# Pacing of the indirect row gathers that GpSimd issues for the second layer's near-edge bursts

A Trainium2 kernel in raw Bass, reviewed for correctness before it was run.

## The reference

~~~python
import numpy as np
import jax
import jax.numpy as jnp
def _softmax(x, axis=-1):
    return jax.nn.softmax(x, axis=axis)
def _gelu(x):
    return jax.nn.gelu(x, approximate=True)
def _silu(x):
    return jax.nn.silu(x)
def _sigmoid(x):
    return jax.nn.sigmoid(x)
def _layernorm(x, axis=-1, eps=1e-05):
    m = jnp.mean(x, axis=axis, keepdims=True)
    v = jnp.var(x, axis=axis, keepdims=True)
    return (x - m) / jnp.sqrt(v + eps)
def _scatter_add(tgt, idx, src, axis=0):
    return tgt.at[idx].add(src)
def _segment_sum(src, seg, n):
    return jax.ops.segment_sum(src, seg, n)
kernel_name = 'mk_gnn_preln_d2_gnn_r8_53ac95'
def setup_inputs(seed: int=0):
    np.random.seed(seed)
    _w = jnp.asarray
    def _rec_inputs():
        import jax
        import jax.numpy as jnp
        _gk = jax.random.key(seed)
        x = -0.0003713 + 1 * jax.random.normal(jax.random.fold_in(_gk, 1), (6250, 256), jnp.float32)
        _s = jax.random.randint(jax.random.fold_in(_gk, 2), (100000,), 0, 6250, jnp.int32)
        _d = jax.random.randint(jax.random.fold_in(_gk, 3), (100000,), 0, 6250, jnp.int32)
        _loop = jnp.arange(6250, dtype=jnp.int32)
        src = jnp.concatenate([_s, _d, _loop])
        dst = jnp.concatenate([_d, _s, _loop])
        _o = jnp.argsort(dst, stable=True)
        src = src[_o]
        dst = dst[_o]
        edge_attr_64 = 0.000189758 + 1.00013 * jax.random.normal(jax.random.fold_in(_gk, 12), (206250, 64), jnp.float32)
        return (x, src, dst, edge_attr_64)
    x, src, dst, edge_attr_64 = _rec_inputs()
    def _L0_gnn_setup():
        import jax, jax.numpy as jnp
        import numpy as np
        N_NODES = 6250
        N_EDGES = 100000
        NODE_DIM = 256
        EDGE_DIM = 64
        HIDDEN = 512
        OUT_DIM = 256
        key = jax.random.key(seed)
        ks = jax.random.split(key, 6)
        node_features = jax.random.normal(ks[0], (N_NODES, NODE_DIM), dtype=jnp.float32)
        edge_index = jax.random.randint(ks[1], (2, N_EDGES), 0, N_NODES, dtype=jnp.int64)
        edge_features = jax.random.normal(ks[2], (N_EDGES, EDGE_DIM), dtype=jnp.float32)
        in_dim = EDGE_DIM + NODE_DIM
        W1 = jax.random.normal(ks[3], (in_dim, HIDDEN), dtype=jnp.float32) * (1.0 / np.sqrt(in_dim))
        b1 = jnp.zeros((HIDDEN,), dtype=jnp.float32)
        W2 = jax.random.normal(ks[4], (HIDDEN, OUT_DIM), dtype=jnp.float32) * (1.0 / np.sqrt(HIDDEN))
        b2 = jnp.zeros((OUT_DIM,), dtype=jnp.float32)
        return {'node_features': node_features, 'edge_index': edge_index, 'edge_features': edge_features, 'W1': W1, 'b1': b1, 'W2': W2, 'b2': b2}
    _L0_gnn_all = _L0_gnn_setup()
    _L0_gnn_in = {k: v for k, v in _L0_gnn_all.items() if k in ('W1', 'b1', 'W2', 'b2')}
    del _L0_gnn_all
    def _L1_gnn_setup():
        import jax, jax.numpy as jnp
        import numpy as np
        N_NODES = 12500
        N_EDGES = 200000
        D_IN = 256
        D_OUT = 256
        key = jax.random.key(seed)
        k1, k2, k3, k4, k5 = jax.random.split(key, 5)
        feat = jax.random.normal(k1, (N_NODES, D_IN), dtype=jnp.float32)
        src = jax.random.randint(k2, (N_EDGES,), 0, N_NODES, dtype=jnp.int32)
        dst = jax.random.randint(k3, (N_EDGES,), 0, N_NODES, dtype=jnp.int32)
        gain = float(np.sqrt(2.0))
        limit = gain * float(np.sqrt(6.0 / (D_IN + D_OUT)))
        w_neigh = jax.random.uniform(k4, (D_OUT, D_IN), minval=-limit, maxval=limit, dtype=jnp.float32)
        w_self = jax.random.uniform(k5, (D_OUT, D_IN), minval=-limit, maxval=limit, dtype=jnp.float32)
        b_self = jnp.zeros((D_OUT,), dtype=jnp.float32)
        return {'feat': feat, 'src': src, 'dst': dst, 'w_neigh': w_neigh, 'w_self': w_self, 'b_self': b_self}
    _L1_gnn_all = _L1_gnn_setup()
    _L1_gnn_in = {k: v for k, v in _L1_gnn_all.items() if k in ('w_neigh', 'w_self', 'b_self')}
    del _L1_gnn_all
    return {'x': x, 'src': src, 'dst': dst, 'edge_attr_64': edge_attr_64, 'L0_gnn_W1': _L0_gnn_in['W1'], 'L0_gnn_b1': _L0_gnn_in['b1'], 'L0_gnn_W2': _L0_gnn_in['W2'], 'L0_gnn_b2': _L0_gnn_in['b2'], 'L1_gnn_w_neigh': _L1_gnn_in['w_neigh'], 'L1_gnn_w_self': _L1_gnn_in['w_self'], 'L1_gnn_b_self': _L1_gnn_in['b_self']}
def reference(x, src, dst, edge_attr_64, L0_gnn_W1, L0_gnn_b1, L0_gnn_W2, L0_gnn_b2, L1_gnn_w_neigh, L1_gnn_w_self, L1_gnn_b_self):
    import jax
    import jax.numpy as jnp
    def _L0_gnn_ref(node_features, edge_index, edge_features, W1, b1, W2, b2):
        import jax, jax.numpy as jnp
        import numpy as np
        N_NODES = 6250
        N_EDGES = 100000
        NODE_DIM = 256
        EDGE_DIM = 64
        HIDDEN = 512
        OUT_DIM = 256
        tgt = edge_index[1]
        agg = jax.ops.segment_sum(edge_features, tgt, num_segments=N_NODES)
        counts = jax.ops.segment_sum(jnp.ones((edge_features.shape[0],), edge_features.dtype), tgt, num_segments=N_NODES)
        agg = agg / jnp.maximum(counts, 1.0)[:, None]
        combined = jnp.concatenate([agg, node_features], axis=1)
        h = jax.nn.relu(combined @ W1 + b1)
        out = h @ W2 + b2
        return out
    def _L1_gnn_ref(feat, src, dst, w_neigh, w_self, b_self):
        import jax, jax.numpy as jnp
        import numpy as np
        N_NODES = 12500
        N_EDGES = 200000
        D_IN = 256
        D_OUT = 256
        n = feat.shape[0]
        summed = jax.ops.segment_sum(feat[src], dst, num_segments=n)
        deg = jax.ops.segment_sum(jnp.ones_like(dst, dtype=feat.dtype), dst, num_segments=n)
        h_neigh_raw = summed / jnp.maximum(deg, 1.0)[:, None]
        h_neigh = h_neigh_raw @ w_neigh.T
        rst = feat @ w_self.T + b_self + h_neigh
        return rst
    edge_index = jnp.stack([src, dst])
    h = jnp.maximum(_layernorm(x, axis=-1), 0.0)
    x = x + _L0_gnn_ref(h, edge_index, edge_attr_64, L0_gnn_W1, L0_gnn_b1, L0_gnn_W2, L0_gnn_b2)
    h = jnp.maximum(_layernorm(x, axis=-1), 0.0)
    x = x + _L1_gnn_ref(h, src, dst, L1_gnn_w_neigh, L1_gnn_w_self, L1_gnn_b_self)
    return x
_drawn_inputs = setup_inputs
def setup_inputs(seed=0):
    import zlib
    import numpy as np
    out = dict(_drawn_inputs(seed))
    spreads = {'L0_gnn_b1': (0.0, 0.1), 'L0_gnn_b2': (0.0, 0.1), 'L1_gnn_b_self': (0.0, 0.1)}
    factors = {}
    for name, (base, spread) in spreads.items():
        noise = np.random.default_rng([zlib.crc32(name.encode()), seed]).standard_normal(out[name].shape)
        drawn = base * np.exp(spread * noise) if base else spread * noise
        out[name] = jnp.asarray(drawn.astype(out[name].dtype))
    for name, factor in factors.items():
        out[name] = (out[name] * factor).astype(out[name].dtype)
    return out
~~~

## The kernel before

This version passed the check below.

Parts that the change does not touch are left out, as marked.

~~~python
from contextlib import ExitStack
import numpy as np
import concourse.bass as bass
from concourse import mybir
from concourse.alu_op_type import AluOpType as ALU
ACT = mybir.ActivationFunctionType
AX = mybir.AxisListType
F32 = mybir.dt.float32
F16 = mybir.dt.float16
BF16 = mybir.dt.bfloat16
I32 = mybir.dt.int32
U32 = mybir.dt.uint32
P = 128
def gnn_kernel(nc, x, src, dst, edges, w1, b1, w2, b2, wneighT, wselfT, bself, out):
    N, D = x.shape
    E, FE = edges.shape
    HID = w1.shape[1]
    DH = D // P
    HB = HID // P
    CH = 8
    GE = CH * P
    G = -(-E // GE)
    GF = G - 1
    REPEATED = GF * GE - (E - GE)
    G0 = min(G, P)
    G1 = G - G0
    T = 2 * (-(-N // (2 * P)))
    NP = T * P
    TF = N // P
    REST = N - TF * P
    TN = TF + 1
    U = T // 2
    WIN = 48
    NW = -(-N // WIN)
    SLOTS = 6
    PARTS = 3
    FULL = G // SLOTS
    TAIL = G - FULL * SLOTS
    LAG = PARTS - 1
    H0 = 7, 7 + U
    XL = 8
    XPARTS = TF // XL
    SPAN = 3
    BODIES = (FULL - H0[0]) // SPAN
    REMAIN = G - (H0[0] + BODIES * SPAN) * SLOTS
    BESIDE = BODIES
    NEED = -(-4 * P // (SPAN * SLOTS))
    LIMIT = NEED, 4 * P - NEED * SLOTS * H0[0]
    NM = 2 * P
    SL = P
    CB = NP // 2 // P
    CT = P // 2
    KEYS = 2 * TN
    SC = 8
    ST = CT // SC
    BC = SC // 2
    KB = 7
    GB = 4
    DB = CB - GB
    DT = 2 * DB
    GT = TN - DT
    NK = DB // KB
    CYCLE = 6
    GW = 32
    GC = 10
    GR = 2 * (P // GW) * GC
    GHALF = GC * (P // GW) // 2
    BURSTS = 2 * GT
    KEY0 = U // 2 - 3
    NOKEY = 1024.0
    SCALE = 2048.0
    EPS = 1e-5
    assert 0 < TAIL < SLOTS and G1 < P and FULL > H0[1] and U % SPAN == 1 and U % 2 == 1
    assert TF % XL == 0 and XPARTS < H0[0] and FE == 64 and NP >= N + WIN and 2 * P >= NEED * LAG
    assert DT == CYCLE * GT and T == TN + 1 and DB % KB == 0 and CB == U and BC * KEYS <= 512
    assert KEY0 == BESIDE + 1 and NK == 3 and E < 2 ** 24 and GR <= P and GB * GR <= 512
    ctx = ExitStack()
    with ctx:
        def sb(name, shape, dt):
            return ctx.enter_context(nc.sbuf_tensor(name, shape, dt))
        def sem(name):
            return ctx.enter_context(nc.semaphore(name))
        def sems(name, n=2):
            return [sem(f"{name}{q}") for q in range(n)]
        table = nc.dram_tensor("h1_table", (NP, 2 * D), F16).ap()
# ... lines 86 to 96 left out
        invT = sb("invT", [P, T], F32)
        wide = sb("wide", [P, 5 * HID + 2 * GB * SL + max(G * CH, GHALF * D - 5 * HID - 2 * GB * SL, 2 * KB * SL)], F32)
        relT = wide[:, 5 * HID + 2 * GB * SL:5 * HID + 2 * GB * SL + G * CH].rearrange("p (g c) -> p g c", c=CH)
        base = sb("base", [1, G], I32)
# ... lines 101 to 108 left out
        gidxf = wide[:, 5 * HID:5 * HID + 2 * GB * SL].rearrange("p (k b s) -> p k b s", k=2, b=GB)
        near = wide[:, 0:GHALF * D].bitcast(F16).rearrange("p (k d) -> p k d", d=2 * D)
        wns = sb("wns", [P, DH, D], F32)
        wss = sb("wss", [P, DH, D], F32)
# ... lines 113 to 165 left out
        neigh16 = more[:, :, :].rearrange("p a s -> p (a s)")
        onenear = neigh16[:, 0:GHALF * GW].rearrange("p (k w) -> p k w", w=GW)
        nearkey = neigh16[:, KB * SL:KB * SL + GB * GR]
        nearsrc = aggn[:, :, :].rearrange("p q n -> p (q n)").bitcast(U32)[:, 0:GB * GR]
# ... lines 170 to 191 left out
        cpl = [ctx.enter_context(nc.psum_tensor(f"couples{n}", [P, 2, 512], F32)) for n in range(2)]
        bank = [cpl[0][:, 0, :], cpl[0][:, 1, :], cpl[1][:, 0, :], cpl[1][:, 1, :]]
        bank16 = bank[1].bitcast(F16)
        bank += [ctx.enter_context(nc.psum_tensor(f"bank{n}", [P, 512], F32))[:, :] for n in range(4, 8)]
# ... lines 196 to 244 left out
        s_one = sem("s_one")
        s_cplp = sem("s_cplp")
        s_adj = sem("s_adj")
        s_dense = sem("s_dense")
# ... lines 249 to 253 left out
        s_nearsrc = sem("s_nearsrc")
        s_rows = sem("s_rows")
        s_onenear = sem("s_onenear")
        s_burst = sem("s_burst")
# ... lines 258 to 318 left out
        def tile_of(v, t):
            return v[:, bass.ds(t, 1), :].rearrange("p a d -> p (a d)")
        block = ctx.enter_context(nc.Block())
        @block.sync
        def _(sp):
            load_index_table(sp, rawi, s_raw, dst)
            def load(i, q, rows_of=None):
                if later(i):
                    sp.wait_ge(s_esum[q], i)
                sp.dma_start(edg[:, q, :, :].rearrange("p c f -> p (c f)"),
                             edge_rows(SLOTS * i + q) if rows_of is None else rows_of).then_inc(s_edges[q], 16)
            for q in range(SLOTS):
                load(0, q)
            with nc.allow_non_contiguous_dma(reason="one index of each group"):
                sp.dma_start(base[0:1, 0:GF], dst[0:GF * GE].rearrange("(g j) -> j g", g=GF)[0:1, :]).then_inc(s_base, 16)
            sp.dma_start(base[0:1, GF:G], dst[E - GE:E - GE + 1].rearrange("(a b) -> a b", a=1)).then_inc(s_base, 16)
            def load_x(part):
                t = part * XL
                sp.dma_start(xr[:, t:t + XL, :],
                             x[t * P:(t + XL) * P, :].rearrange("(t p) d -> p t d", p=P)).then_inc(s_x[part], 16)
                if part == XPARTS - 1:
                    sp.dma_start(xr[0:REST, TF, :], x[TF * P:N, :]).then_inc(s_x[part], 16)
            def load_weights():
                sp.dma_start(b2bc[:, :], b2.rearrange("(a n) -> a n", a=1).broadcast_to([P, D])).then_inc(s_w, 16)
                sp.dma_start(bsbc[:, :], bself.rearrange("(a n) -> a n", a=1).broadcast_to([P, D])).then_inc(s_w, 16)
                sp.dma_start(w1a[0:FE, :], w1[0:FE, :]).then_inc(s_w, 16)
                sp.dma_start(w1b[:, :, :], w1[FE:FE + D, :].rearrange("(h p) n -> p h n", p=P)).then_inc(s_w, 16)
                sp.dma_start(w2s[:, :, :], w2.rearrange("(h p) n -> p h n", p=P)).then_inc(s_w, 16)
                sp.dma_start(wns[:, :, :], wneighT.rearrange("(h p) n -> p h n", p=P)).then_inc(s_w, 16)
                sp.dma_start(wss[:, :, :], wselfT.rearrange("(h p) n -> p h n", p=P)).then_inc(s_w, 16)
                with nc.allow_non_contiguous_dma(reason="a bias on the partitions"):
                    sp.dma_start(b1T[:, :], b1.rearrange("(h p) -> p h", p=P)).then_inc(s_w, 16)
            sp.wait_ge(s_zero, 2)
            load_x(0)
            with sp.If(in_windows(sp)):
                def load_slots(i):
                    for q in range(SLOTS):
                        load(i, q)
                for i in range(1, H0[0]):
                    load_slots(i)
                    if i < XPARTS:
                        load_x(i)
                load_weights()
                loop(sp, load_slots, H0[0], FULL)
                for q in range(TAIL - 1):
                    load(FULL, q)
                load(FULL, TAIL - 1, last_edge_rows)
            with sp.Else():
                for part in range(1, XPARTS):
                    load_x(part)
                load_weights()
                def load_any(g, rows_of=None):
                    sp.wait_ge(a_group, g)
                    sp.dma_start(edg[:, 0, :, :].rearrange("p c f -> p (c f)"),
                                 edge_rows(g) if rows_of is None else rows_of).then_inc(a_edges, 16)
                loop(sp, load_any, 1, GF)
                load_any(GF, last_edge_rows)
            def store_h1(i, q):
                u = 2 * i + q
                sp.wait_ge(s_tab[q], i + 1)
                sp.dma_start(table[bass.ds(2 * u * P, 2 * P), :].rearrange("(t p) d -> p t d", p=P),
                             htab[:, bass.ds(2 * u, 2), :]).then_inc(n_table, 16)
            def store_two(i):
                store_h1(i, 0)
                store_h1(i, 1)
            loop(sp, store_two, 0, U // 2)
            store_h1(U // 2, 0)
            with sp.If(in_places(sp)):
                def result(t, m, q, n=P):
                    sp.wait_ge(s_res, m + 1)
                    sp.dma_start(out[bass.ds(t * P, n), :], finished[q][0:n, :]).then_inc(s_out[q], 16)
                def cycle(i, last=False):
                    for c in range(CYCLE):
                        result(CYCLE * i + c, (CYCLE + 1) * i + c, c % 2)
                    result(DT + i, (CYCLE + 1) * i + CYCLE, 2, REST if last else P)
                loop(sp, cycle, 0, GT - 1)
                cycle(GT - 1, last=True)
                sp.wait_ge(s_out[0], 16 * (DT // 2))
                sp.wait_ge(s_out[1], 16 * (DT // 2))
                sp.wait_ge(s_out[2], 16 * GT)
            with sp.Else():
                sp.wait_ge(s_adj, ST)
                load_index_table(sp, raw1i[:, 0], n_raw, dst)
                load_index_table(sp, raw1i[:, 1], n_raw, src)
                def any_result(t, n=P):
                    sp.wait_ge(n_res, t + 1)
                    sp.dma_start(out[bass.ds(t * P, n), :], hbuf[0:n, 0, 0, :]).then_inc(n_out, 16)
                loop(sp, any_result, 0, TF)
                any_result(TF, REST)
                sp.wait_ge(n_out, 16 * TN)
        @block.gpsimd
        def _(pool):
            pool.memset(xr[:, TF:T, :], 0.0).then_inc(s_zero, 1)
            pool.memset(w1a[:, :], 0.0).then_inc(s_zero, 1)
            pool.memset(viol[:, :], 0.0)
            pool.memset(epst[:, :], EPS)
            pool.memset(ident[:, :], 0.0)
            pool.memset(ones[:, :], 1.0)
            pool.memset(below[:, :, :], 0.0)
            pool.memset(tiles_before[:, :], 0.0)
            pool.iota(iota[:, :], pattern=[[1, WIN]], base=0, channel_multiplier=0,
                      allow_small_or_imprecise_dtypes=True)
            pool.iota(iota16[:, :], pattern=[[1, P]], base=0, channel_multiplier=0,
                      allow_small_or_imprecise_dtypes=True)
            pool.iota(limit[:, :], pattern=[[LIMIT[0] * P, 2]], base=LIMIT[1], channel_multiplier=LIMIT[0],
                      allow_small_or_imprecise_dtypes=True)
            pool.iota(node0[:, :], pattern=[[2 * P, DB]], base=0, channel_multiplier=2,
                      allow_small_or_imprecise_dtypes=True)
            pool.memset(below_windows[:, :, :], 0.0)
            pool.iota(gchunki[:, :], pattern=[[0, 1]], base=0, channel_multiplier=1)
            pool.iota(gnode0[:, :], pattern=[[2 * P, GB]], base=2 * P * DB, channel_multiplier=GW,
                      allow_small_or_imprecise_dtypes=True)
            pool.drain()
            pool.affine_select(out=ident[:, :], in_=ident[:, :], compare_op=ALU.not_equal, fill=1.0,
                               base=0, pattern=[[-1, P]], channel_multiplier=1)
            pool.drain()
            pool.tensor_copy(ident16[:, :], ident[:, :])
            for k in range(2):
                pool.affine_select(out=below[:, k, :], in_=below[:, k, :], compare_op=ALU.is_ge, fill=1.0,
                                   base=k * P, pattern=[[-2, P]], channel_multiplier=1)
                pool.affine_select(out=below_windows[:, k, :].rearrange("p (t c w) -> p t c w", t=2, c=GC),
                                   in_=below_windows[:, k, :].rearrange("p (t c w) -> p t c w", t=2, c=GC),
                                   compare_op=ALU.is_ge, fill=1.0, base=k * P, pattern=[[-P, 2], [0, GC], [-GW, P // GW]],
                                   channel_multiplier=1)
            pool.affine_select(out=tiles_before[:, :], in_=tiles_before[:, :], compare_op=ALU.is_ge, fill=1.0,
                               base=0, pattern=[[-2, CB]], channel_multiplier=1).then_inc(s_const, 1)
            pool.memset(acc[:, :], 0.0).then_inc(s_const, 1)
            pool.memset(aggn[:, :, :], 0.0)
            pool.wait_ge(s_idx_act, CH)
            mask_repeated(pool, relP[:, GF, :, :]).then_inc(s_masked, 1)
            def add_b2(u):
                pool.wait_ge(s_h0, 2 * u + 2)
                v = xr[:, bass.ds(2 * u, 2), :]
                pool.tensor_tensor(v, v, b2bc[:, :].unsqueeze(1).broadcast_to([P, 2, D]), ALU.add).then_inc(s_b2, 1)
            with pool.If(in_windows(pool)):
                pool.wait_ge(s_w, 8 * 16)
                loop(pool, add_b2, 0, U)
            with pool.Else():
                pool.wait_ge(a_trc, CH)
                mask_repeated(pool, dstT0[:, GF, :]).then_inc(s_masked, 1)
                pool.wait_ge(s_w, 8 * 16)
                loop(pool, add_b2, 0, U)
            pool.wait_ge(s_start, 1)
            for b in range(DB):
                for k, v in enumerate((dst, src)):
                    pool.indirect_dma_start(kreg[:, k, b, :], None, v.rearrange("(e a) -> e a", a=1),
                                            bass.IndirectOffsetOnAxis(ap=startu[:, b:b + 1], axis=0)).then_inc(s_places, 16)
                if b % KB == KB - 1:
                    pool.wait_ge(s_places, 16 * 2 * (b + 1))
            for b in range(GB):
                for k, v in enumerate((dst, src)):
                    pool.indirect_dma_start(gidx[0:GR, k, b, :], None, v.rearrange("(e a) -> e a", a=1),
                                            bass.IndirectOffsetOnAxis(ap=gstart[:, b:b + 1], axis=0)).then_inc(s_near, 16)
            with pool.If(in_places(pool)):
                pool.wait_ge(n_table, 16 * U)
                pool.wait_ge(s_nearsrc, 1)
                for n in range(BURSTS):
                    if n > 0:
                        pool.wait_ge(s_burst, n)
                    for k in range(GHALF):
                        pool.wait_ge(s_cplp, min((CYCLE // 2 * n + 1) * ST + k, DT * ST))
                        pool.indirect_dma_start(near[:, k, :], None, table,
                                                bass.IndirectOffsetOnAxis(ap=nearsrc[:, n * GHALF + k:n * GHALF + k + 1],
                                                                          axis=0)).then_inc(s_rows, 16)
            with pool.Else():
                pool.wait_ge(n_trc, 2 * CH)
                mask_repeated(pool, dstT1[:, GF, :]).then_inc(s_masked, 2)
                def any_group(n):
                    pool.wait_ge(n_table, 16 * U)
                    pool.wait_ge(n_stage, n)
                    for c in range(CH):
                        pool.indirect_dma_start(rows[:, c, :], None, table,
                                                bass.IndirectOffsetOnAxis(ap=stage[:, c:c + 1], axis=0)).then_inc(n_rows, 16)
                loop(pool, any_group, 1, G + 1)
        @block.scalar
        def _(act):
            for c in range(CH):
                act.wait_ge(s_idx_tr, c + 1)
                act.activation(relP[:, :, c, :], bank[c % 2][:, 0:G].unsqueeze(2).broadcast_to([P, G, 2]),
                               ACT.Copy).then_inc(s_idx_act, 1)
            unused = hids[:, :, :, :].rearrange("p q b n -> p (q b) n")
            def passes(part):
                lo, hi = part * XL, (part + 1) * XL if part < XPARTS - 1 else T
                act.wait_ge(s_x[part], 32 if part == XPARTS - 1 else 16)
                for t in range(lo, hi):
                    if t % 8 == 0:
                        act.drain()
                    act.activation(unused[:, t % 8, :], xr[:, t, :], ACT.Copy, accum_out=ln0[:, 0, t:t + 1])
                act.drain()
                act.activation(ln0[:, 1, lo:hi], ln0[:, 0, lo:hi], ACT.Copy, scale=-1.0 / D)
                act.drain()
                for t in range(lo, hi):
                    if t % 8 == 0 and t > lo:
                        act.drain()
                    act.activation(unused[:, t % 8, :], xr[:, t, :], ACT.Square, bias=ln0[:, 1, t:t + 1], scale=1.0,
                                   accum_out=ln0[:, 2, t:t + 1])
            act.wait_ge(s_viol, 1)
            for part in range(XPARTS):
                passes(part)
            act.drain()
            act.activation(ln0[:, 3, :], ln0[:, 2, :], ACT.Sqrt, bias=epst[:, 0:1], scale=1.0 / D).then_inc(s_sd0, 1)
            def hidden(i, q, own=0):
                if later(i):
                    act.wait_ge(s_outp[q], i)
                for k in range(2):
                    act.wait_ge(s_hidp[q], 2 * i + k + 1)
                    for b in range(2):
                        ins = act.activation(hids[:, q, 2 * k + b, :], bank[4 + k - 2 * q * own][:, b * NM:(b + 1) * NM],
                                             ACT.Relu, bias=b1T[:, 2 * k + b:2 * k + b + 1])
                    ins.then_inc(s_hids[q], 1)
            def sd_of(i, q):
                act.wait_ge(s_var1[q], i + 1)
                act.activation(sd[:, q, :], ve[:, q, :], ACT.Sqrt).then_inc(s_sd1[q], 1)
            def h1(i, q):
                u = 2 * i + q
                act.wait_ge(s_ln1[q], i + 1)
                act.activation(rs1[:, bass.ds(2 * u, 2)], rsq[:, q, :], ACT.Copy)
                act.activation(nm1[:, bass.ds(2 * u, 2)], nmq[:, q, :], ACT.Copy)
                if later(i):
                    act.wait_ge(s_tab[q], i)
                for t in range(2):
                    act.activation(hbuf[:, q, t, :], tile_of(xr, 2 * u + t),
                                   ACT.Relu, bias=nmq[:, q, t:t + 1], scale=rsq[:, q, t:t + 1])
                act.drain()
                act.activation(htab[:, bass.ds(2 * u, 2), 0:D], hbuf[:, q, :, :], ACT.Copy).then_inc(s_hi[q], 1)
            def h0(u):
                if later(u):
                    act.wait_ge(s_h0tr, u)
                else:
                    act.wait_ge(s_ln0, 1)
                for t in range(2):
                    act.activation(h0buf[:, t, :], tile_of(xr, 2 * u + t), ACT.Relu, bias=ln0[:, 5, bass.ds(2 * u + t, 1)],
                                   scale=ln0[:, 4, bass.ds(2 * u + t, 1)]).then_inc(s_h0, 1)
            def copy_h0(u):
                act.wait_ge(s_h0tr, u + 1)
                act.activation(h0T[:, bass.ds(2 * u, 2), :, :],
                               bank[3].rearrange("p (t h n) -> p t h n", t=2, h=DH), ACT.Copy).then_inc(s_h0T, 1)
            with act.If(in_windows(act)):
                def span(k, pairs=SPAN):
                    begun, due = (not isinstance(k, int) or k >= back for back in (1, 2))
                    if due:
                        h1(k - 2, 0)
                    h0(SPAN * k)
                    if begun:
                        hidden(k - 1, 0)
                    if due:
                        sd_of(k - 2, 1)
                    copy_h0(SPAN * k)
                    if due:
                        h1(k - 2, 1)
                    if pairs > 1:
                        h0(SPAN * k + 1)
                    if begun:
                        hidden(k - 1, 1)
                    if pairs > 1:
                        copy_h0(SPAN * k + 1)
                        h0(SPAN * k + 2)
                    if begun:
                        sd_of(k - 1, 0)
                    if pairs > 1:
                        copy_h0(SPAN * k + 2)
                for k in range(3):
                    span(k)
                loop(act, span, 3, BODIES)
                span(BODIES, pairs=1)
                h1(BODIES - 1, 0)
                sd_of(BODIES - 1, 1)
                h1(BODIES - 1, 1)
            with act.Else():
                for c in range(CH):
                    act.wait_ge(a_tr, c + 1)
                    act.activation(dstT0[:, :, c], bank[c % 2][:, 0:G], ACT.Copy).then_inc(a_trc, 1)
                def both_h0(u):
                    h0(u)
                    copy_h0(u)
                both_h0(0)
                loop(act, both_h0, 1, U)
                def any_layer0(i):
                    hidden(i, 0)
                    hidden(i, 1)
                    for q in range(2):
                        sd_of(i, q)
                    for q in range(2):
                        h1(i, q)
                any_layer0(0)
                loop(act, any_layer0, 1, BESIDE)
            def copy_keys(n):
                act.wait_ge(s_keytr, n + 1)
                act.activation(pairs16[:, 0, bass.ds(n * KB * P, KB * P), :],
                               bank16[:, 0:KB * P].unsqueeze(2).broadcast_to([P, KB * P, 2]), ACT.Copy).then_inc(s_keyT, 1)
            def copy_places(n):
                act.wait_ge(s_lotr, n + 1)
                act.activation(pairs16[:, 1, bass.ds(n * KB * P, KB * P), :],
                               bank16[:, 0:KB * P].unsqueeze(2).broadcast_to([P, KB * P, 2]), ACT.Copy).then_inc(s_loT, 1)
            def layer0(i, n=None):
                hidden(i, 0)
                hidden(i, 1, own=1)
                if n is not None:
                    copy_keys(n)
                for q in range(2):
                    sd_of(i, q)
                for q in range(2):
                    h1(i, q)
                if n is not None:
                    copy_places(n)
            loop(act, layer0, BESIDE, KEY0)
            for n in range(3):
                layer0(KEY0 + n, n)
            hidden(U // 2, 0)
            sd_of(U // 2, 0)
            h1(U // 2, 0)
            act.wait_ge(s_tab[0], U // 2 + 1)
            act.wait_ge(s_tab[1], U // 2)
            def copy_counts(t, par, s):
                act.wait_ge(s_cplp, t * ST + s + 1)
                step = adj[:, par, :, :].rearrange("p n h -> p (n h)")[:, s * SC * KEYS:(s + 1) * SC * KEYS]
                act.activation(step.rearrange("p (a k) -> p a k", a=2),
                               cpl[s % 2][:, :, 0:BC * KEYS], ACT.Copy).then_inc(s_adj, 1)
            def h1_tile(t, m):
                if later(m):
                    act.wait_ge(s_trp, m)
                act.activation(h1buf[:, :], tile_of(xr, t), ACT.Relu,
                               bias=nm1[:, bass.ds(t, 1)], scale=rs1[:, bass.ds(t, 1)]).then_inc(s_h1, 1)
            def copy_transposed(m):
# ... lines 643 to 645 left out
                act.activation(bothT, bank[6][:, :], ACT.Copy).then_inc(s_trs, 1)
            for s in range(ST):
                copy_counts(0, 0, s)
            with act.If(in_places(act)):
                def tile(i, c, first=False, last=False):
                    t, m = CYCLE * i + c, (CYCLE + 1) * i + c - 1
                    if not first and not last:
                        act.wait_ge(s_dense, t)
                    for s in range(ST):
                        if not last:
                            copy_counts(t + 1, (c + 1) % 2, s)
                        if not first:
# ... lines 658 to 661 left out
                            if c == 0 and s == 4:
                                h1_tile(DT + i - 1, m)
                            if c == 0 and s == 5:
                                copy_transposed(m)
                tile(0, 0, first=True)
                for c in range(1, CYCLE):
                    tile(0, c)
                with act.Fori(1, GT - 1) as i:
                    for c in range(CYCLE):
                        tile(i, c)
                for c in range(CYCLE):
                    tile(GT - 1, c, last=(c == CYCLE - 1))
                m = (CYCLE + 1) * GT - 2
                h1_tile(DT - 1, m)
                copy_transposed(m)
                h1_tile(TN - 1, m + 1)
# ... lines 678 to 709 left out
        def _(pe):
# ... lines 711 to 875 left out
            def couples(t, s):
                n = t * ST + s
                pe.wait_ge(s_one, n + 1)
                if isinstance(n, int) and n < 2:
# ... lines 880 to 883 left out
                for c in range(SC):
                    ins = pe.matmul(cpl[q][:, c // BC, (c % BC) * KEYS:(c % BC + 1) * KEYS], onesrc[:, q, c, :],
                                    onekey[:, q, c, :], start=True, stop=True)
                ins.then_inc(s_cplp, 1)
            def dense(t, par, h0_, h1_):
                for h in range(h0_, h1_):
# ... lines 890 to 907 left out
            def near_sums(n, half, before):
                if before is not None:
                    pe.wait_ge(s_res, before)
                pe.wait_ge(s_rows, 16 * GHALF * (n + 1))
                pe.wait_ge(s_onenear, n + 1)
                for k in range(GHALF):
                    w = k % (P // GW)
                    ins = pe.matmul(bank[7][w * GW:(w + 1) * GW, :], onenear[:, k, :], near[:, k, :],
                                    start=(half == 0 and k < P // GW), stop=(half == 1 and k >= GHALF - P // GW))
                ins.then_inc(s_burst, 1)
            for s in range(ST):
                couples(0, s)
            with pe.If(in_places(pe)):
                cut = [TN * s // ST for s in range(ST + 1)]
                def tile(i, c, first=False, last=False):
                    t, par, m = CYCLE * i + c, c % 2, (CYCLE + 1) * i + c - 1
                    pe.wait_ge(s_adj, t * ST + ST)
                    if isinstance(i, int) and i == 0 and c < 2:
                        pe.wait_ge(s_nearsrc, 1)
                    else:
                        pe.wait_ge(s_res, m - (c < 2))
                    for s in range(ST):
                        if not last:
                            couples(t + 1, s)
# ... lines 932 to 941 left out
                    ins.then_inc(s_dense, 1)
                    if c == CYCLE // 2 - 1:
                        near_sums(2 * i, 0, (CYCLE + 1) * i if later(i) else None)
                    if c == CYCLE - 1:
                        near_sums(2 * i + 1, 1, None)
                tile(0, 0, first=True)
                for c in range(1, CYCLE):
                    tile(0, c)
                with pe.Fori(1, GT - 1) as i:
                    for c in range(CYCLE):
                        tile(i, c)
                for c in range(CYCLE):
                    tile(GT - 1, c, last=(c == CYCLE - 1))
                m = (CYCLE + 1) * GT - 2
                transposes(m)
                products(m, bank[5])
                transposes(m + 1)
                products(m + 1, bank[7])
            with pe.Else():
                pe.wait_ge(s_adj, ST)
                for c in range(CH):
                    for k in range(2):
# ... lines 964 to 1008 left out
        def _(dve):
# ... lines 1010 to 1018 left out
            for b, m in ((0, G0), (1, G1)):
                dve.tensor_reduce(viol[0:m, 2 * b + 1:2 * b + 2], relr[0:m, b, :], AX.X, ALU.max)
                dve.tensor_reduce(viol[0:m, 2 * b + 2:2 * b + 3], relr[0:m, b, :], AX.X, ALU.min)
                dve.tensor_tensor(viol[0:m, 8 + b:9 + b], limit[0:m, b:b + 1], raw[0:m, b, 0:1], ALU.subtract)
            dve.drain()
            dve.tensor_scalar(viol[:, 5:6], viol[:, 1:2], viol[:, 3:4], float(WIN - 1), ALU.max, ALU.subtract)
            dve.tensor_scalar(viol[:, 6:7], viol[:, 2:3], viol[:, 4:5], -1.0, ALU.min, ALU.mult)
            dve.drain()
            dve.tensor_tensor(viol[:, 7:8], viol[:, 5:6], viol[:, 6:7], ALU.max)
# ... lines 1028 to 1032 left out
            dve.drain()
            dve.tensor_scalar(flag[0:1, 0:1], viol[0:1, 7:8], 0.0, 1.0, ALU.max, ALU.min).then_inc(s_flag, 1)
            def layernorm0():
                dve.wait_ge(s_sd0, 1)
# ... lines 1037 to 1093 left out
            def keys(n):
# ... lines 1095 to 1109 left out
                dve.tensor_reduce(noplace[:, bass.ds(n, 1)], away, AX.X, ALU.add)
                dve.scalar_tensor_tensor(key16[n % 2], key, NOKEY, away, ALU.min, ALU.max).then_inc(s_keys, 1)
            def layer0(i, n=None, last=False):
                all_means(i + 1, 0)
# ... lines 1114 to 1226 left out
            dve.wait_ge(s_startp, 1)
            dve.tensor_scalar(gstart[:, :], bank[1][0:GR, 0:GB], gchunk[:, 2:3], float(E - SL), ALU.add, ALU.min)
            dve.tensor_scalar(gshift[:, :], bank[1][0:GR, 0:GB], gchunk[:, 2:3], float(E - SL), ALU.add, ALU.subtract)
            dve.tensor_scalar(startu[:, :], bank[0][:, 0:DB], float(E - SL), None, ALU.min).then_inc(s_start, 1)
            for n in range(4):
                layer0(BESIDE + n, n if n < NK else None, last=(n == 3))
# ... lines 1233 to 1260 left out
            def one_hots(t, s):
                n = t * ST + s
                q = s % 2
                if not isinstance(n, int) or n >= 2:
                    dve.wait_ge(s_cplp, n - 1)
                for o, k, size in ((onesrc, 1, P), (onekey, 0, KEYS)):
                    ins = dve.tensor_tensor(o[:, q, :, :].rearrange("p c (v d) -> p c v d", d=2),
# ... lines 1268 to 1271 left out
            dve.wait_ge(s_loT, 1)
            for s in range(ST):
                one_hots(0, s)
            dve.wait_ge(s_loT, NK)
# ... lines 1276 to 1280 left out
            with dve.If(in_places(dve)):
# ... lines 1282 to 1297 left out
                def one_near(n):
                    if later(n):
                        dve.wait_ge(s_burst, n)
                    dve.tensor_tensor(onenear, iota16[:, 0:GW].unsqueeze(1).broadcast_to([P, GHALF, GW]),
                                      nearkey[:, bass.ds(n * GHALF, GHALF)].unsqueeze(2).broadcast_to([P, GHALF, GW]),
                                      ALU.is_equal).then_inc(s_onenear, 1)
                def tile(i, c, first=False, last=False):
                    t, m, par = CYCLE * i + c, (CYCLE + 1) * i + c - 1, c % 2
                    before = m - (c == 0)
                    for s in range(ST):
                        if not last:
                            one_hots(t + 1, s)
                        if s == 0 and c == CYCLE // 2 - 1:
                            one_near(2 * i)
                        if s == 0 and c == CYCLE - 1:
                            one_near(2 * i + 1)
                        if first:
# ... lines 1315 to 1317 left out
                        if c == 0 and s == 3:
                            sum_parts(DT + i - 1, m, s_burst, 2 * i, bank[7])
                        if s == 6:
                            stored = CYCLE // 2 * i + (c - 1) // 2
                            result(t - 1, before, 1 - par, stored if later(stored) else None, bank[5 - par])
                        if c == 0 and s == 7:
                            result(DT + i - 1, m, 2, i - 1 if not isinstance(i, int) or i > 1 else None, bank[7])
                tile(0, 0, first=True)
                for c in range(1, CYCLE):
                    tile(0, c)
                with dve.Fori(1, GT - 1) as i:
                    for c in range(CYCLE):
                        tile(i, c)
                for c in range(CYCLE):
                    tile(GT - 1, c, last=(c == CYCLE - 1))
                m = (CYCLE + 1) * GT - 2
                sum_parts(DT - 1, m, s_dense, DT, bank[5])
                result(DT - 1, m, 1, DT // 2 - 1, bank[5])
                sum_parts(TN - 1, m + 1, s_burst, BURSTS, bank[7])
                result(TN - 1, m + 1, 2, GT - 1, bank[7])
# ... lines 1338 to 1377 left out
_INS = ["x", "src", "dst", "edge_attr_64", "L0_gnn_W1", "L0_gnn_b1", "L0_gnn_W2", "L0_gnn_b2",
        "L1_gnn_w_neigh", "L1_gnn_w_self", "L1_gnn_b_self"]
_TRANSPOSED = ("L1_gnn_w_neigh", "L1_gnn_w_self")
def kernel(**inputs):
# ... lines 1382 to 1387 left out
    for name in _INS:
# ... lines 1389 to 1391 left out
        args.append(nc.dram_tensor(f"in_{name}_dram", a.shape, _mybir.dt.from_np(a.dtype), kind="ExternalInput").ap())
    n, d = inputs["x"].shape
    out = nc.dram_tensor("out_dram", (n, d), _mybir.dt.float32, kind="ExternalOutput").ap()
# ... lines 1395 to 1398 left out
~~~

## The change

The gathers that fill `near` from the h1 table were released one by one as the PE's couple matmuls advanced on `s_cplp`. The new version frees them from the matmul schedule. GpSimd keeps a short window of gathers in flight and issues the next one once gathers issued earlier have completed, counted on `s_rows`. The burst handshake with the PE through `s_burst` and `s_rows` stays as it was.

~~~diff
--- before.py
+++ after.py
@@ -475,9 +475,10 @@
                 for n in range(BURSTS):
                     if n > 0:
                         pool.wait_ge(s_burst, n)
                     for k in range(GHALF):
-                        pool.wait_ge(s_cplp, min((CYCLE // 2 * n + 1) * ST + k, DT * ST))
+                        if n * GHALF + k > 2:
+                            pool.wait_ge(s_rows, 16 * (n * GHALF + k - 2))
                         pool.indirect_dma_start(near[:, k, :], None, table,
                                                 bass.IndirectOffsetOnAxis(ap=nearsrc[:, n * GHALF + k:n * GHALF + k + 1],
                                                                           axis=0)).then_inc(s_rows, 16)
             with pool.Else():
~~~

## The check

The check is the build for the chip, then a run in the instruction-level simulator with its race detector on. The run must end, and the outputs must be finite and agree with the reference within bounds. The ways it can end:

A. it passes
B. a data race: two accesses to the same memory (SBUF, PSUM or DRAM) that nothing orders, a PSUM bank conflict among them
C. a semaphore race: a wait that different increments can meet, or an increment or clear that is not ordered with a wait and can change what the wait sees
D. deadlock or hang: instructions wait on each other for ever, whether the build finds the cycle, the simulator stops, or the run times out
E. NaN or inf turns up in an output or on the way
F. wrong values: finite, but they differ from the reference by more than the check allows
G. a read of memory that was never written or still holds another tile's data, or an access out of bounds
H. the build refuses the kernel: no space, an operand or instruction that the hardware rules do not allow, or a check of the builder such as low-precision accumulation
I. the chip stops the program with an error

## The review, before the run

**Sizes.** N=6250 gives TF=48, TN=49, U=25, DB=21, DT=42 and GT=7. GHALF is 20, BURSTS is 14 and ST is 8, so 280 gathers pass through `near`, each adding 16 to `s_rows`.

**Semaphore `s_rows` (least trusted).** Let j = `n * GHALF + k`. Gathers j = 0, 1, 2 are issued with no wait between them. At j = 3 the pool executes `pool.wait_ge(s_rows, 16 * 1)`.
- Three gathers can be outstanding on that one semaphore at this point, worth 48 increments. Nothing says which of them supply the 16.
- Gather 1 could finish first, or the three could contribute a mixture.
- The Trainium skill's DMA page says a DMA's increments come from engines that finish independently. It also says two DMAs in flight on one semaphore let an intermediate value pass before the earlier one has landed, and it advises one semaphore per in-flight slot.
- The situation recurs at j = 4 (wait 32, four issued) and through k = 19.
- In later bursts, `s_burst >= n` already implies 16·20·n, so k = 0, 1, 2 wait on settled values. From k = 3 the wait is again for 16·(20n+1) with three gathers outstanding.

The rest of the kernel avoids this shape:
- Loads use `s_edges[q]` and `s_x[part]`, one semaphore per slot or part.
- Stores use `s_out[q]`.
- `s_places` is waited at `16 * 2 * (b + 1)`, which is everything issued so far.
- `n_table` is waited only at its total, `16 * U`.

Before the change, the visible wait on `s_rows` was the PE's `16 * GHALF * (n + 1)`. The next burst cannot start until `s_burst`, so that value had one possible set of increments. The new wait is the only one visible that stops part-way through outstanding DMAs. A detector that requires a wait to be met by definite increments should report it. It could pass only if gathers on the one GpSimd queue are treated as completing in order.

**Does data depend on the ambiguous wait?** No. Each gather in a burst writes its own `near[:, k, :]`, and the PE reads only after the full count. The values would therefore be right even when the wait passes early. The exposure is the semaphore itself.

**Does removing `s_cplp` expose `near`?**
- `near` covers words 0–5119 of `wide`, over the weight area (2560 words), `gidxf` (1024) and part of the tail.
- `pool.wait_ge(n_table, 16 * U)` follows all h1 stores, and so the layer-0 matmuls that read W1 and W2.
- `pool.wait_ge(s_nearsrc, 1)` follows the index work. The PE uses the same semaphore before its first dense tiles, which suggests that the transposes and copies out of `gidxf` precede it. The producing lines are not shown.
- The old first wait was only `s_cplp >= 8`, the tile-0 couples, so it added little protection here.
- `relT` is filled in the initial index phase and read for the layer-0 edge sums.

**Reuse across bursts.** `pool.wait_ge(s_burst, n)` follows the last `near_sums` matmul of burst n-1, so overwriting `near` is ordered.

**Table reads.** The full `n_table` count precedes every gather.

**Deadlock.** Each new wait asks for at most j-2 gathers out of j already issued, and `s_burst` does not depend on later gathers. No cycle appears. At most three gathers are in flight, fewer than the 14 the `s_places` loop allows.

**Indices, shapes, PSUM, numerics.** The gather operands and `nearsrc` slices are unchanged. `bank[7]` is still gated by the PE's unchanged waits. No arithmetic changed.

**Chances.** A 24%, B 4%, C 68%, D 1%, E 0.5%, F 1%, G 1%, H 0.4%, I 0.1%.

Forecast: C

## The result

The version failed with a semaphore race.

~~~text
SemaphoreRace: Pool (I-750) waits for semaphore $194 s_rows >= 16, which can be met by Pool (I-741) (incremented it to 16) and also by Pool (I-747) (incremented it to 48): on hardware the wait may pass after either.
~~~

## The repair

A later version passed the same check. Against the failing version:

~~~diff
--- before.py
+++ after.py
@@ -55,18 +55,19 @@
     ST = CT // SC
     BC = SC // 2
     KB = 7
     GB = 4
     DB = CB - GB
     DT = 2 * DB
     GT = TN - DT
     NK = DB // KB
     CYCLE = 6
+    LANES = 4
     GW = 32
     GC = 10
     GR = 2 * (P // GW) * GC
     GHALF = GC * (P // GW) // 2
     BURSTS = 2 * GT
     KEY0 = U // 2 - 3
     NOKEY = 1024.0
     SCALE = 2048.0
     EPS = 1e-5
@@ -246,19 +247,19 @@
         s_cplp = sem("s_cplp")
         s_adj = sem("s_adj")
         s_dense = sem("s_dense")
         s_sumN = sem("s_sumN")
         s_h1 = sem("s_h1")
         s_near = sem("s_near")
         s_nearin = sem("s_nearin")
         s_neartr = sem("s_neartr")
         s_nearsrc = sem("s_nearsrc")
-        s_rows = sem("s_rows")
+        s_rows = sems("s_rows_", LANES)
         s_onenear = sem("s_onenear")
         s_burst = sem("s_burst")
         s_trp = sem("s_trp")
         s_trs = sem("s_trs")
         s_outq = sem("s_outq")
         s_res = sem("s_res")
         s_out = sems("s_out_", 3)
         a_tr = sem("a_tr")
         a_trc = sem("a_trc")
@@ -312,18 +313,20 @@
                                    tab[0:m, b, :].rearrange("g (p c) -> g c p", c=CH)[:, c, :], ident[0:m, 0:m])
             return ins
         def mask_repeated(pool, v):
             return pool.affine_select(out=v, in_=v, compare_op=ALU.is_ge, fill=-NOKEY * 8, base=-REPEATED,
                                       pattern=[[1, CH]] + [[0, 2]] * (len(v.shape) - 2), channel_multiplier=CH)
         def tile_pairs(v, g):
             return v[:, bass.ds(g, 1), :, :].rearrange("p a c d -> p (a c) d")
         def tile_of(v, t):
             return v[:, bass.ds(t, 1), :].rearrange("p a d -> p (a d)")
+        def landed(n, lane):
+            return 16 * (-(-(n - lane) // LANES))
         block = ctx.enter_context(nc.Block())
         @block.sync
         def _(sp):
             load_index_table(sp, rawi, s_raw, dst)
             def load(i, q, rows_of=None):
                 if later(i):
                     sp.wait_ge(s_esum[q], i)
                 sp.dma_start(edg[:, q, :, :].rearrange("p c f -> p (c f)"),
                              edge_rows(SLOTS * i + q) if rows_of is None else rows_of).then_inc(s_edges[q], 16)
@@ -470,23 +473,24 @@
                     pool.indirect_dma_start(gidx[0:GR, k, b, :], None, v.rearrange("(e a) -> e a", a=1),
                                             bass.IndirectOffsetOnAxis(ap=gstart[:, b:b + 1], axis=0)).then_inc(s_near, 16)
             with pool.If(in_places(pool)):
                 pool.wait_ge(n_table, 16 * U)
                 pool.wait_ge(s_nearsrc, 1)
                 for n in range(BURSTS):
                     if n > 0:
                         pool.wait_ge(s_burst, n)
                     for k in range(GHALF):
-                        if n * GHALF + k > 2:
-                            pool.wait_ge(s_rows, 16 * (n * GHALF + k - 2))
+                        j = n * GHALF + k
+                        if j > 2:
+                            pool.wait_ge(s_rows[(j - 3) % LANES], landed(j - 2, (j - 3) % LANES))
                         pool.indirect_dma_start(near[:, k, :], None, table,
                                                 bass.IndirectOffsetOnAxis(ap=nearsrc[:, n * GHALF + k:n * GHALF + k + 1],
-                                                                          axis=0)).then_inc(s_rows, 16)
+                                                                          axis=0)).then_inc(s_rows[j % LANES], 16)
             with pool.Else():
                 pool.wait_ge(n_trc, 2 * CH)
                 mask_repeated(pool, dstT1[:, GF, :]).then_inc(s_masked, 2)
                 def any_group(n):
                     pool.wait_ge(n_table, 16 * U)
                     pool.wait_ge(n_stage, n)
                     for c in range(CH):
                         pool.indirect_dma_start(rows[:, c, :], None, table,
                                                 bass.IndirectOffsetOnAxis(ap=stage[:, c:c + 1], axis=0)).then_inc(n_rows, 16)
@@ -903,19 +907,20 @@
                 pe.wait_ge(s_trs, m + 1)
                 for k, w in enumerate((wns, wss)):
                     for h in range(DH):
                         ins = pe.matmul(into[:, 0:D], bothT[:, (2 * k + h) * P:(2 * k + h + 1) * P], w[:, h, :],
                                         start=(k == 0 and h == 0), stop=(k == 1 and h == DH - 1))
                 ins.then_inc(s_outq, 1)
             def near_sums(n, half, before):
                 if before is not None:
                     pe.wait_ge(s_res, before)
-                pe.wait_ge(s_rows, 16 * GHALF * (n + 1))
+                for lane in range(LANES):
+                    pe.wait_ge(s_rows[lane], 16 * (GHALF // LANES) * (n + 1))
                 pe.wait_ge(s_onenear, n + 1)
                 for k in range(GHALF):
                     w = k % (P // GW)
                     ins = pe.matmul(bank[7][w * GW:(w + 1) * GW, :], onenear[:, k, :], near[:, k, :],
                                     start=(half == 0 and k < P // GW), stop=(half == 1 and k >= GHALF - P // GW))
                 ins.then_inc(s_burst, 1)
             for s in range(ST):
                 couples(0, s)
             with pe.If(in_places(pe)):
~~~

## Which parts matter

Each of these was run through the same check:

- only the part of the repair at lines 64 to 64 (from `GW = 32`) of the failing version: failed with a semaphore race, as before

## Why

**The fault.** The lines at fault are the new wait and the increment it shares:

`if n * GHALF + k > 2:`
`pool.wait_ge(s_rows, 16 * (n * GHALF + k - 2))`
`.then_inc(s_rows, 16)`

Let j = n · GHALF + k, with GHALF = 20. In the first burst, j = 0, 1 and 2 issue their gathers with no wait on `s_rows` between them, and each adds 16 to that one semaphore. At j = 3 the pool waits for 16 · (3 − 2) = 16. This is the only trip whose wait value is 16, so it is the wait in the message.

Three gathers are outstanding there, worth 48 in total. The tool gives I-741 as the increment that reached 16 and I-747 as the one that reached 48. Those values fit the first and third gathers. Nothing orders one completion before another, so a value of 16 does not say that gather 0 has landed. The same shape recurs at every j from k = 3 to k = 19 of each burst. The run shows only the first instance.

**Why the earlier kernel passed.** It paced the gathers on `s_cplp`. The only printed wait on `s_rows` was the PE's `16 * GHALF * (n + 1)`, which is everything issued so far. The pool issues no further gather until `s_burst`, so that value needs every issued gather to have landed.

**The repair.** It splits `s_rows` into four semaphores. Gather j increments `s_rows[j % LANES]`, and the wait before gather j goes to lane `(j - 3) % LANES`.
- When the wait runs, the gathers not yet known to have landed are j−1, j−2 and j−3, which sit in three different lanes.
- The next gather on the waited lane is j+1, which is not yet issued.
- `landed(j - 2, lane)` counts the lane's gathers up to and including j−3. For j = 3 it is 16 · ⌈1/4⌉ = 16, and for j = 7 it is 16 · ⌈5/4⌉ = 32.
- The previous gather on the lane, j−7, was waited for at trip j−4. The value can therefore be reached only when gather j−3 has landed.

The PE side changes to match. Each burst puts 20 / 4 = 5 gathers in each lane, so it waits for `16 * (GHALF // LANES) * (n + 1)` on all four lanes. This is a cure and not a silencing, because each pool wait now names one definite gather, and each PE wait names all the gathers issued so far on its lane.

**Which lines matter.** The part run on its own holds only `LANES = 4`. Nothing in the failing version uses that constant, and the run failed as before. It is needed only by the other lines. The semaphore list, `landed`, the pool lines and the PE loop depend on one another and were not run apart.

**Not settled.** The runs do not show whether three lanes would do; 20 is not a multiple of 3, so the PE's counts would need another form. They also do not show why the tool names the increment to 48 and not the one to 32.

## On a chip

The printed code points to no wrong value: each gather in a burst writes its own `near[:, k, :]`, and the PE reads only after the full count. The Trainium skill's page "DMA: Bandwidth & Descriptors" says a shared semaphore can pass an intermediate value before an earlier DMA has landed, so on a chip the wait could release a gather early and let more than three be unfinished at once. Whether that would strain the GpSimd descriptor ring is not shown.

## The review in hindsight

The review was right, and the deciding step was to count outstanding increments at one trip: three gathers worth 48 against a wait for 16 at j = 3. Comparing this with the other DMA semaphores that the review lists, which are kept one per slot or part or waited on at the total issued, made the new wait stand out.

There is one real flaw, in the deadlock paragraph: "At most three gathers are in flight". That takes the wait to mean that gather j−3 has landed, which the review had already denied by allowing "a mixture". At j = 4 the wait is for 32, and four gathers each half complete would supply it. The fifth would then be issued with all four unfinished. The slip did not affect the forecast.

The 24% left for a pass rested on gathers of one queue being treated as completing in order. The skill's DMA page says that one queue does not order completions, so that share could have been smaller.

## What to carry to other kernels

When a change adds a wait on a DMA semaphore, list every DMA that may have been issued and not yet landed at that point. If more than one of them increments that semaphore, none of these was issued behind a wait for the others, and the wait asks for more than is already known to have landed but for less than the total of all increments issued on it so far, it names no particular DMA. A sliding window that waits for its oldest transfer alone needs its in-flight transfers on separate semaphores, with every other consumer's counts split to match. Issuing the transfers on one queue does not replace this.
